# A change to a kernel

A Trainium2 kernel in raw Bass. Each change is traced through the code before it is run; then its result is given, and at the end why.

## The inputs

From the reference program:

~~~python
kernel_name = 'mk_sandwich_d1_jaxref_r4_a225a8'
_drawn_inputs = setup_inputs
def setup_inputs(seed: int=0):
    np.random.seed(seed)
    _w = jnp.asarray
    def _L0_attn_setup():
        import jax, jax.numpy as jnp
        import numpy as np
        import math
        B, N, D, H = (8, 1024, 256, 16)
        DH = D // H
        key = jax.random.key(seed)
        k1, k2, k3, k4 = jax.random.split(key, 4)
        s = 1.0 / math.sqrt(D)
        return {'x': jax.random.normal(k1, (B, N, D), dtype=jnp.float32), 'Wqk': jax.random.normal(k2, (D, D), dtype=jnp.float32) * s, 'Wv': jax.random.normal(k3, (D, D), dtype=jnp.float32) * s, 'Wo': jax.random.normal(k4, (D, D), dtype=jnp.float32) * s, 'tau': jnp.ones((H, 1, 1), dtype=jnp.float32)}
    _L0_attn_in = _L0_attn_setup()
    def _L0_ffn_setup():
        import jax, jax.numpy as jnp
        import numpy as np
        import math
        D_MODEL = 256
        D_FF = 1024
        NUM_EXPERTS = 8
        NUM_SHARED = 1
        E_ROUTED = NUM_EXPERTS - NUM_SHARED
        TOP_K = 2
        CAP_FACTOR = 1.25
        B, S = (4, 512)
        T = B * S
        CAPACITY = math.ceil(CAP_FACTOR * T * TOP_K / E_ROUTED)
        SHARED_SCALE = 1.0
        def _layernorm(x, g, b, eps=1e-05):
            mu = jnp.mean(x, axis=-1, keepdims=True)
            var = jnp.mean((x - mu) ** 2, axis=-1, keepdims=True)
            return (x - mu) * jax.lax.rsqrt(var + eps) * g + b
        key = jax.random.key(seed)
        ks = jax.random.split(key, 10)
        s = 0.02
        return {'x': jax.random.normal(ks[0], (B, S, D_MODEL), dtype=jnp.float32), 'ln_g': jnp.ones((D_MODEL,), jnp.float32), 'ln_b': jnp.zeros((D_MODEL,), jnp.float32), 'Wr': jax.random.normal(ks[1], (D_MODEL, E_ROUTED), jnp.float32) * s, 'W1': jax.random.normal(ks[2], (E_ROUTED, D_MODEL, D_FF), jnp.float32) * s, 'W3': jax.random.normal(ks[3], (E_ROUTED, D_MODEL, D_FF), jnp.float32) * s, 'W2': jax.random.normal(ks[4], (E_ROUTED, D_FF, D_MODEL), jnp.float32) * s, 'W1s': jax.random.normal(ks[5], (D_MODEL, D_FF), jnp.float32) * s, 'W3s': jax.random.normal(ks[6], (D_MODEL, D_FF), jnp.float32) * s, 'W2s': jax.random.normal(ks[7], (D_FF, D_MODEL), jnp.float32) * s}
    _L0_ffn_in = _L0_ffn_setup()
    _d = {'L0_attn_x': _L0_attn_in['x'], 'L0_attn_Wqk': _L0_attn_in['Wqk'], 'L0_attn_Wv': _L0_attn_in['Wv'], 'L0_attn_Wo': _L0_attn_in['Wo'], 'L0_attn_tau': _L0_attn_in['tau'], 'L0_ffn_ln_g': _L0_ffn_in['ln_g'], 'L0_ffn_ln_b': _L0_ffn_in['ln_b'], 'L0_ffn_Wr': _L0_ffn_in['Wr'], 'L0_ffn_W1': _L0_ffn_in['W1'], 'L0_ffn_W3': _L0_ffn_in['W3'], 'L0_ffn_W2': _L0_ffn_in['W2'], 'L0_ffn_W1s': _L0_ffn_in['W1s'], 'L0_ffn_W3s': _L0_ffn_in['W3s'], 'L0_ffn_W2s': _L0_ffn_in['W2s']}
    _x0 = _d['L0_attn_x']
    _d['L0_attn_x'] = jax.random.normal(jax.random.fold_in(jax.random.key(seed), 1), (4, 2048, 256), dtype=_x0.dtype)
    del _x0
    return _d
def setup_inputs(seed=0):
    import zlib
    import numpy as np
    out = dict(_drawn_inputs(seed))
    spreads = {'L0_attn_tau': (1.0, 0.2), 'L0_ffn_ln_g': (1.0, 0.2), 'L0_ffn_ln_b': (0.0, 0.1)}
    factors = {}
    for name, (base, spread) in spreads.items():
        noise = np.random.default_rng([zlib.crc32(name.encode()), seed]).standard_normal(out[name].shape)
        drawn = base * np.exp(spread * noise) if base else spread * noise
        out[name] = jnp.asarray(drawn.astype(out[name].dtype))
    for name, factor in factors.items():
        out[name] = (out[name] * factor).astype(out[name].dtype)
    return out
~~~

## The kernel

This version passes the check below. Parts that the changes do not touch are left out, as marked.

~~~python
from contextlib import ExitStack
import numpy as np
import concourse.bass as bass
from concourse import mybir
ALU = mybir.AluOpType
ACT = mybir.ActivationFunctionType
AX = mybir.AxisListType
F32 = mybir.dt.float32
F32R = mybir.dt.float32r
BF16 = mybir.dt.bfloat16
I32 = mybir.dt.int32
U32 = mybir.dt.uint32
P = 128
EPS = 1e-5
BIG = 3.0e38
OPEN = 4
TOP_K = 2
NOMINAL_TOKENS = 4 * 512
class Chain:
    def __init__(self, eng, sem, base):
        self.eng, self.sem, self.base, self.n = eng, sem, base, 0
    def step(self, ins):
        self.n += 1
        ins.then_inc(self.sem, 1)
# ... lines 25 to 29 left out
def sandwich_kernel(nc, x_in, Wqk, Wv, Wo, tau, ln_g, ln_b, Wr, W1, W3, W2, W1s, W3s, W2s, x_turned, out):
    B, N, D = x_in.shape
# ... lines 32 to 34 left out
    KC = D // P
    HB = P // DH
    F = W1s.shape[1]
    FM = F // P
    E = Wr.shape[1]
    CAP = -(-int(NOMINAL_TOKENS * TOP_K * 5) // (4 * E))
    GT = 4
    GW = GT * P
    NT = T // P
    NG = T // GW
    GB = N // GW
    TB = N // P
    ST = -(-CAP // P)
    LASTW = CAP - (ST - 1) * P
    HELD = 2
    FIRST = NG - HELD
    HALF = ST // 2
    UW = D + 2
    TOK, GAP = D, D + 1
# ... lines 54 to 75 left out
    with ExitStack() as ctx:
        def sb(name, shape, dt=F32):
            return ctx.enter_context(nc.sbuf_tensor("sb_" + name, shape, dt))
        def sem(name):
            return ctx.enter_context(nc.semaphore(name))
        bank = [ctx.enter_context(nc.psum_tensor(f"bank{i}", [P, 512], F32)) for i in range(8)]
        ident = sb("ident", [P, P])
        ones = sb("ones", [P, P])
        zrow = sb("zrow", [P, D])
        onesb = sb("onesb", [P, P], BF16)
        earlier = sb("earlier", [P, P], BF16)
        headmask = sb("headmask", [P, HB, DH])
        slot = sb("slot", [P, ST])
        row1 = sb("row1", [P, E * ST])
        rank = sb("rank", [P, E])
        tokid = sb("tokid", [P, NT])
# ... lines 92 to 99 left out
        gcol = sb("gcol", [P, KC])
        bcol = sb("bcol", [P, KC])
# ... lines 102 to 112 left out
        ln_o = sb("ln_o", [P, GT, D])
        xnorm = [xn, ln_o]
        x2 = sb("x2", [P, 2, GT, D])
# ... lines 116 to 124 left out
        hfull = sb("hfull", [P, KC, GW])
        h_hi = sb("h_hi", [P, 2, KC, GW], F32R)
        h_lo = sb("h_lo", [P, 2, KC, GW], F32R)
# ... lines 128 to 131 left out
        flat_h = lambda a: a[:, :, :].rearrange("p k n -> p (k n)")
        stage_first = [rowsf[:, 0:GT * D], rowsf[:, GT * D:2 * GT * D], flat4(ysb[:, 0, :, :])]
# ... lines 134 to 139 stand in the diff
                  by_tile(rowsf[:, 0:GT * D]), by_tile(rowsf[:, GT * D:2 * GT * D])]
        last_y = [xin[:, 0, :, :], xin[:, 1, :, :], xn[:, :, :], hr[:, :, :].rearrange("p k (t d) -> p (k t) d", d=D),
# ... lines 142 to 150 left out
        stB = sb("stB", [P, GT, 6])
        mvB = sb("mvB", [P, GT, 2])
# ... lines 153 to 155 left out
        st2 = sb("st2", [P, GT, 6])
        mv2 = sb("mv2", [P, GT, 2])
        ve2 = sb("ve2", [P, GT])
        rstd2 = sb("rstd2", [P, GT])
# ... lines 160 to 198 left out
        vec_in = sem("vec_in")
        tau_in = sem("tau_in")
        const_ok = sem("const_ok")
# ... lines 202 to 208 left out
        xn_ok = sem("xn_ok")
# ... lines 210 to 215 left out
        m_chain = sem("m_chain")
        m_pe = sem("m_pe")
# ... lines 218 to 223 stand in the diff
        b_rstd = sem("b_rstd")
        b_nb = sem("b_nb")
        lno_ok = sem("lno_ok")
        xres_in = [sem(f"xres_in{i}") for i in range(2)]
        x2_ok = sem("x2_ok")
# ... lines 229 to 231 left out
        u_ok = sem("u_ok")
        sent = [sem(f"sent{i}") for i in range(GB)]
        ut_ps = sem("ut_ps")
        hT_ok = sem("hT_ok")
# ... lines 236 to 252 left out
        w_hi = sem("w_hi")
        w_lo = sem("w_lo")
# ... lines 255 to 261 left out
        hhi_ok = sem("hhi_ok")
        hlo_ok = sem("hlo_ok")
# ... lines 264 to 285 left out
        NCONST = 21
        H_LOADS = 16 * (GB - 1)
        MA, MP, MD = 6, 6, 5
        PIECES = 6
# ... lines 290 to 296 left out
        def shared_chunk(b, j, wide=False):
            c = Chunk(b * GB + j, (j + HELD) % 2, 0, [P] * GT, b * H_LOADS + 16 * j, PIECES, wide=wide)
            c.stored = b * (8 * GB) + 16 * (j // 2)
            return c
# ... lines 301 to 320 left out
        def held_chunks(body, between=lambda place: None):
# ... lines 322 to 327 left out
        def piece(j, wset, stage):
            if j < 4:
                return wup_hi[wset][:, j // 2, j % 2, :], wup_lo[wset][:, j // 2, j % 2, :], stage[j % 3]
            m0 = (j - 4) * (FM // 2)
            return (wdn_hi[wset][:, m0:m0 + FM // 2, :], wdn_lo[wset][:, m0:m0 + FM // 2, :],
                    stage[j % 3].rearrange("p (m d) -> p m d", d=D))
# ... lines 334 to 337 left out
        BEFORE = 56
        END = 2 * FM * FIRST
        schedule = [[] for _ in range(BEFORE + END)]
        def put(b, origin, q, names):
            for name, at in names:
                schedule[BEFORE + origin + at].append((name, b, q))
        X_STEPS = (("x_stats", 0), ("x_norm", 3), ("x_high", 4), ("x_part", 5), ("x_gram", 7))
        T_STEPS = (("x_turned", (13, 16, 18, 20)), ("x_keep", (16, 18, 21, 23)), ("x_low", (17, 19, 22, 24)))
# ... lines 346 to 352 stand in the diff
                   ("u_norm", 9), ("u_turn0", 11), ("u_turn1", 12), ("u_route", 14), ("u_copy", 15))
        O_NAMES = [name for name, _ in O_STEPS]
        R_NAMES = ("r_top", "r_next", "u_count", "u_slot", "u_place")
        def put_routing(b, origin, pairs, firsts):
            for pair in range(2):
                put(b, origin, pair, zip(R_NAMES, pairs[pair]))
            for q in range(GB):
                put(b, origin, q, [(f"u_send{t}", firsts[q] + t) for t in range(GT)])
        for name, places in X_FIRST_AT:
            for q, at in enumerate(places):
# ... lines 363 to 378 stand in the diff
        put(0, 0, 0, [("h_first", -5)])
        put_routing(0, 0, ((8, 8, 11, 11, 12), (21, 23, 26, 27, 28)), (13, 17, 33, 37))
        X_AT, MIX_AT = (None, 14, 72, 131), (None, 46, 105, 164)
        for b in range(1, B):
            put(b, X_AT[b] - 8 if b > 1 else 0, 0, [("x_first", 0)])
# ... lines 384 to 393 left out
        for j in range(PIECES):
            put(B - 1, 0, j, [("w_next", 157 if j < 3 else 181 + 2 * j), ("w_high", 182 + 2 * j), ("w_low", 184 + 2 * j)])
        put(B - 1, 0, 0, [("indices", 200)])
        def o_bank(b, q):
# ... lines 398 to 403 stand in the diff
                    steps[name](b, q)
        CLEARS = 32 // CLEAR
        block = ctx.enter_context(nc.Block())
        @block.sync
        def _(sp):
            for k in range(2):
                sp.dma_start(x2[:, k, :, :], x_t[k]).then_inc(xres_in[k], 16)
# ... lines 411 to 414 left out
            def load_piece(w, j, up, dn, stage):
                if not (isinstance(w, int) and w == 0 and j < 3):
                    sp.wait_ge(w_lo, w * PIECES + (j - 2))
                    sp.sem_inc(sp_go, 1)
                if j < 4:
                    src = up[j // 2][(j % 2) * P:(j % 2 + 1) * P, :]
                    dst = stage[j % 3]
                else:
                    half = FM // 2
                    src = dn.rearrange("(m p) d -> p m d", p=P)[:, (j - 4) * half:(j - 3) * half, :]
                    dst = stage[j % 3].rearrange("p (m d) -> p m d", d=D)
                sp.dma_start(dst, src).then_inc(stage_in[j % 3], 16)
            def load_x(b, q):
                sp.dma_start(xin[:, q % 2, :, :], x_t[b * GB + q]).then_inc(x_in_s[q % 2], 16)
# ... lines 429 to 435 stand in the diff
                sp.sem_inc(sp_go, 1)
                sp.dma_start(turned_at(b, q), xT_t[b][:, :, q * GW:(q + 1) * GW]).then_inc(xT_in[q], 16)
# ... lines 438 to 442 left out
            def next_x(b, q):
                if b > 0 and q < 2:
                    sp.wait_ge(xn_ok, OPEN + b * GB + (q + 1))
                    sp.sem_inc(sp_go, 1)
                    load_x(b, q + 2)
            def load_res(b, q):
                sp.wait_ge(u_ok, OPEN + b * GB + (q - 1 if q >= 2 else 0))
# ... lines 450 to 452 left out
                sp.dma_start(x2[:, q % 2, :, :], x_t[b * GB + q]).then_inc(xres_in[q % 2], 16)
# ... lines 454 to 457 left out
            def store_x2(b, q):
                sp.wait_ge(x2_ok, OPEN + b * GB + (q + 1))
                sp.sem_inc(sp_go, 1)
                sp.dma_start(x2_t[b * GB + q], x2[:, q % 2, :, :]).then_inc(x2_out[q % 2], 16)
# ... lines 462 to 484 left out
            steps = {"x_turned": load_turned, "x_first": first_x, "x_norm": next_x, "m_dots": first_res, "u_stats": store_x2, "u_turn0": next_res,
                     "u_turn1": store_h, "clear": clear, "w_load": w_load, "w_next": w_next}
            def load_h(b, j):
# ... lines 488 to 495 left out
                sp.dma_start(flat_h(hfull), hT_d[n]).then_inc(h_in, 16)
# ... lines 497 to 501 left out
            def weight(dst, src, done):
                sp.dma_start(dst if dst is tsb else dst[:, :, :],
                             src.rearrange("(k p) n -> p k n", p=P)).then_inc(done, 16)
# ... lines 505 to 517 left out
            with nc.allow_non_contiguous_dma(reason="vectors of 256 values"):
                for dst, src in ((gcol, ln_g), (bcol, ln_b)):
                    sp.dma_start(dst[:, :], src.rearrange("(k p) -> p k", p=P)).then_inc(vec_in, 16)
                for h in range(HB):
                    src = tau.rearrange("(k h) a b -> (a b) h k", h=HB)[:, h, :]
                    sp.dma_start(taus[h * DH:(h + 1) * DH, :], src.broadcast_to([DH, KC])).then_inc(tau_in, 16)
            sp.wait_ge(const_ok, NCONST)
            for place in range(-BEFORE, 0):
                attend(steps, place)
# ... lines 527 to 533 stand in the diff
                    attend(steps, 2 * FM * n + place)
            for n in range(FIRST):
# ... lines 536 to 542 left out
            def load_held(h):
                sp.wait_ge(hlo_ok, held_chunk(h).n)
                sp.dma_start(flat_h(hfull), hT_d[FIRST + h]).then_inc(h_in, 16)
# ... lines 546 to 557 left out
            sp.wait_ge(w_lo, PIECES * (E + 2))
# ... lines 559 to 576 left out
        def _(pool):
            v = nc.gpsimd
            n_const = [0]
            def made(ins, settle=False):
                n_const[0] += 1
                ins.then_inc(const_ok, 1)
                if settle:
                    pool.wait_ge(const_ok, n_const[0])
# ... lines 585 to 606 left out
            made(v.affine_select(out=earlier[:, :], in_=onesb[:, :], compare_op=ALU.is_ge, fill=0.0, base=-1,
# ... lines 608 to 610 left out
            made(v.affine_select(out=headmask[:, :, :], in_=headmask[:, :, :], compare_op=ALU.is_ge, fill=0.0,
                                 base=0, pattern=[[-DH, HB], [0, DH]], channel_multiplier=1), True)
# ... lines 613 to 630 stand in the diff
            def o_rstd(b, q):
                pool.wait_ge(b_var, b * GB + (q + 1))
                v.tensor_tensor(rstdB[:, :], veB[:, :], mhalf[:, :], ALU.pow).then_inc(b_rstd, 1)
            def u_rstd(b, q):
                pool.wait_ge(b_var2, b * GB + (q + 1))
                v.tensor_tensor(rstd2[:, :], ve2[:, :], mhalf[:, :], ALU.pow).then_inc(b_rstd2, 1)
            def u_send(t):
                def step(b, q):
                    if t == 0:
                        pool.wait_ge(r_slot, OPEN + b * 2 + (q // 2 + 1))
                        if isinstance(b, int) and b == 0 and q == 0:
                            for k in range(2):
                                pool.wait_ge(none_in[k], 16 * CLEARS // 2)
                        if q > 1:
                            pool.wait_ge(sent[q - 2], b * SENT + SENT)
                        else:
                            pool.wait_ge(sent[q + 2], b * SENT)
                        pool.sem_inc(pool_go, 1)
                    for c in range(2):
                        pool.indirect_dma_start(sent_d, bass.IndirectOffsetOnAxis(ap=sendto[:, q, t, c:c + 1], axis=0),
# ... lines 651 to 657 stand in the diff
            def gather(e, part):
                if not (isinstance(e, int) and e == 0):
                    pool.wait_ge(gathered[part], e * (16 * HALF))
                pool.sem_inc(pool_go, 1)
                v.tensor_copy(gcur[:, part, :], gidx[:, bass.ds(e * ST + part * HALF, HALF)]).then_inc(g_cur, 1)
# ... lines 663 to 736 left out
        def _(act_e):
            s = nc.scalar
            def x_high(b, q):
                act_e.wait_ge(xn_ok, OPEN + b * GB + (q + 1))
                act_e.wait_ge(g_done, OPEN + b * GB + q - 1)
                s.activation(xx[q % 2][:, :, 0, :], xnorm[q % 2][:, :, :], ACT.Copy).then_inc(xhi_ok, 1)
            def x_keep(b, q):
                cols = slice(q * GW, (q + 1) * GW)
                act_e.wait_ge(xT_in[q], 16 * (b + 1))
                act_e.wait_ge(o_ok, OPEN + (b - 1) * GB + (q + 1))
                s.activation(xT_hi[:, :, cols], turned_at(b, q), ACT.Copy).then_inc(xthi_ok, 1)
            def m_step(dst, src, ready, count, func=ACT.Copy):
                def step(b, q):
                    act_e.wait_ge(ready, b * (MP if ready is m_pe else MD) + count)
                    s.activation(dst, src, func).then_inc(m_act, 1)
                return step
            def m_gram(b, q):
                act_e.wait_ge(g_done, OPEN + b * GB + GB)
                act_e.wait_ge(x2_ok, OPEN + b * GB)
                if b == 0:
                    s.activation(gf[:, 0, :], bank[4][:, 0:D], ACT.Copy).then_inc(m_act, 1)
                    return
                s.activation(gs[:, 0, :], bank[4][:, :], ACT.Copy)
                s.activation(gs[:, 1, P:2 * D], bank[5][:, P:2 * D], ACT.Copy).then_inc(m_act, 1)
# ... lines 761 to 764 left out
            def o_apply(b, q):
                act_e.wait_ge(b_nb, b * GB + (q + 1))
                act_e.wait_ge(x2_ok, OPEN + b * GB + q)
# ... lines 768 to 776 stand in the diff
                        act_e.wait_ge(vec_in, 48)
                    if q == 0:
                        act_e.wait_ge(hlo_ok, b * GB)
                    else:
                        act_e.wait_ge(h_out, OPEN + b * H_LOADS + 16 * (q - 1))
                    s.activation((hfull if q == 0 else hr)[:, k, :], bank[6 + k][:, :], ACT.Identity,
                                 scale=gcol[:, k:k + 1], bias=bcol[:, k:k + 1]).then_inc(hT_ok, 1)
                return step
            tflat = flat4(tsb)
            steps = {"x_high": x_high, "x_keep": x_keep, "m_gram": m_gram,
                     "m_keep_t": m_step(tflat, bank[4][:, :], m_pe, 2), "m_keep_s": keep_s,
                     "m_exp": m_step(lc[:, :, :], lc[:, :, :], m_dve, 3, ACT.Exp),
# ... lines 789 to 791 left out
            def prep(c, k):
                if c.expert is not None:
                    act_e.wait_ge(ht_ps, OPEN + c.x * 2 + (k + 1))
                    act_e.wait_ge(hlo_ok, c.n)
                    s.activation(hfull[:, k, 0:c.w], bank[7][:, 0:c.w], ACT.Identity,
                                 scale=gcol[:, k:k + 1], bias=bcol[:, k:k + 1]).then_inc(hf_ok, 1)
                if k == KC - 1:
                    if c.expert is not None:
                        act_e.wait_ge(hf_ok, c.x * 2 + 2)
                    elif c.held or c.n % GB:
                        act_e.wait_ge(h_in, c.landed)
                    else:
                        act_e.wait_ge(hT_ok, OPEN + c.n * 2 + 2)
                    if not (isinstance(c.n, int) and c.n == 0):
                        act_e.wait_ge(b_ps, OPEN + (c.n - 1) * FM)
                    s.activation(h_hi[:, c.slot, :, 0:c.w], hfull[:, :, 0:c.w], ACT.Copy).then_inc(hhi_ok, 1)
            def high_piece(w, j, wset, stage):
                if j == 0:
                    if isinstance(w, int) and w == 1:
                        act_e.wait_ge(o_ok, OPEN + NG)
                        act_e.wait_ge(g_done, OPEN + NG)
                    elif not (isinstance(w, int) and w == 0):
                        act_e.wait_ge(dn_done, OPEN + w * (2 * FM) + FM * (FIRST - 4))
                hi, lo, src = piece(j, wset, stage)
# ... lines 816 to 821 left out
            def take_y(c):
                act_e.wait_ge(dn_done, OPEN + c.n * FM + FM)
                if c.expert is None:
# ... lines 825 to 828 left out
                    else:
                        act_e.wait_ge(y_out[c.slot], OPEN + c.stored)
                    for h in range(2):
                        ins = s.activation(flat4(ysb[:, c.slot, 2 * h:2 * h + 2, :]), bank[2 + h][:, :], ACT.Copy)
                else:
                    act_e.wait_ge(y_out[c.slot], OPEN + 16 * stored(c.slot))
                    act_e.wait_ge(ysb_free[c.slot], c.expert + 1)
# ... lines 836 to 841 left out
            def body(prev, c, nxt, between=lambda place: None):
                for m in range(FM):
# ... lines 844 to 848 left out
                    s.activation(act[:, m % 2, 0:c.w], a[:, 0:c.w], ACT.Silu).then_inc(silu_ok, 1)
# ... lines 850 to 852 left out
                    elif prev is not None:
                        high(prev, FM - 1)
                    if m in (4, 5) and nxt is not None:
                        prep(nxt, m - 4)
                    between(2 * m + 1)
# ... lines 858 to 864 stand in the diff
            for prev, c, nxt in first_chunks():
                body(prev, c, nxt, lambda place: attend(steps, 2 * FM * c.n + place))
            def body_and_weights(prev, c, nxt):
                def weights(place):
                    if place in WEIGHTS_AT and c.slot == 1:
                        high_piece(c.expert + 2, WEIGHTS_AT.index(place), 1 - c.wset, stage_later)
                body(prev, c, nxt, weights)
            routed_chunks(act_e, body_and_weights)
            def last_norm(g, half):
# ... lines 874 to 876 left out
                for t in range(2 * half, 2 * half + 2):
                    ins = s.activation(y[:, t, :], y[:, t, :], ACT.Identity,
                                       scale=t_scale[g % 3][:, t:t + 1], bias=t_bias[g % 3][:, t:t + 1])
                if half == 1:
                    ins.then_inc(t_act, 1)
            def last_pass(place):
                at = place - place % 2 - 2
# ... lines 884 to 892 left out
        def _(pe):
            t_ = nc.tensor
# ... lines 895 to 926 left out
            def m_times_wqk(b, q):
# ... lines 928 to 939 left out
            def m_dots(b, q):
# ... lines 941 to 946 left out
            def m_rowdiag(b, q):
                pe.wait_ge(m_dve, b * MD + 2)
                t_.matmul(bank[5][:, 0:KC * P], ones[:, :], hr[:, 0, KC * P:2 * KC * P],
                          start=True, stop=True).then_inc(m_pe, 1)
            def m_times_wo(b, q):
                pe.wait_ge(m_dve, b * MD + 4)
# ... lines 953 to 955 left out
            def m_times_wv(b, q):
# ... lines 957 to 963 left out
            def o_mix(b, q):
                if q == 0:
                    pe.wait_ge(m_dve, b * MD + MD)
                pe.wait_ge(xtlo_ok, b * GB + (q + 1))
                if not (isinstance(b, int) and b == 0):
                    pe.wait_ge(lno_ok, OPEN + b * GB + q)
                elif q > 1:
                    pe.wait_ge(lno_ok, OPEN + (1 if q == 2 else 3))
                for t in range(GT):
                    o = bank[o_bank(b, q) + t // 2][:, (t % 2) * D:(t % 2 + 1) * D]
                    cols = slice(q * GW + t * P, q * GW + (t + 1) * P)
# ... lines 975 to 983 stand in the diff
                        if q == GB - 1:
                            pe.wait_ge(r_read, OPEN + b * 2 + 1)
                    else:
                        pe.wait_ge(lg_ok, OPEN + b * GB + q)
                    for t in range(GT):
                        ins = t_.transpose(bank[6 + k][:, t * P:(t + 1) * P], u[q][:, t, k * P:(k + 1) * P], ident[:, :])
                    ins.then_inc(ut_ps, 1)
                return step
            def u_route(b, q):
                pe.wait_ge(hT_ok, OPEN + b * (2 * GB) + (2 * q + 2))
                if b == 0 and q == 0:
                    pe.wait_ge(vec_in, 48)
# ... lines 996 to 1001 left out
            def u_count(b, pair):
                pe.wait_ge(r_oh, b * 2 + (pair + 1))
                if pair == 0:
                    pe.wait_ge(hT_ok, OPEN + b * (2 * GB) + 5)
                else:
                    pe.wait_ge(hT_ok, OPEN + b * (2 * GB) + 2 * GB)
# ... lines 1008 to 1016 left out
            steps = {"x_gram": x_gram, "m_turn": m_turn,
# ... lines 1018 to 1020 left out
            def turn(c, k):
                if k == 0:
                    pe.wait_ge(gathered[c.slot], c.landed)
                if not (isinstance(c.x, int) and c.x == 0 and k == 0):
                    pe.wait_ge(hf_ok, c.x * 2 + k)
                for t, w in enumerate(c.widths):
                    ins = t_.transpose(bank[7][:, t * P:t * P + w], rows[0:w, c.slot, t, k * P:(k + 1) * P],
# ... lines 1028 to 1041 stand in the diff
                                    k == 0, k == KC - 1)
                    ins.then_inc(full, 1)
            def down(c, m):
                pe.wait_ge(alo_ok, OPEN + c.n * FM + (m + 1))
                if m == 0:
                    pe.wait_ge(y_sb, OPEN + c.n)
                    if isinstance(c.n, int) and c.n == 0:
                        pe.wait_ge(lno_ok, OPEN + 2)
                        pe.wait_ge(w_lo, c.opening)
# ... lines 1051 to 1057 left out
            def body(prev, c, nxt, between=lambda place: None):
                first_wide = c.wide and prev is not None and not prev.wide
                for m in range(FM):
# ... lines 1061 to 1068 left out
                    between(2 * m + 1)
            pe.wait_ge(const_ok, NCONST)
            pe.wait_ge(wv_in, 16)
            for k in range(KC):
                for c in range(KC):
# ... lines 1074 to 1081 stand in the diff
            held_chunks(body)
            for m in (FM - 2, FM - 1):
                down(held_chunk(HELD - 1), m)
        @block.vector
# ... lines 1086 to 1093 stand in the diff
                for t in range(GT):
                    ins = v.bn_aggr(mv_[:, t, :], st_[:, t, :])
                ch.link(ins)
            def x_from(b, q):
                return x2[:, q, :, :] if b == 0 and q < 2 else xin[:, q % 2, :, :]
            def x_stats(b, q):
                if b == 0 and q < 2:
                    dve.wait_ge(xres_in[q], 16)
# ... lines 1102 to 1106 left out
                v.tensor_scalar(veX[:, q, :], mvX[:, q % 2, :, 1], EPS, None, ALU.add).then_inc(a_var, 1)
            def x_norm(b, q):
# ... lines 1109 to 1119 left out
                ins.then_inc(xn_ok, 1)
            def x_low(b, q):
# ... lines 1122 to 1153 left out
            def m_logits(b, q):
# ... lines 1155 to 1168 left out
                ins.then_inc(m_dve, 1)
            def m_softmax(b, q):
# ... lines 1171 to 1177 left out
                for k in range(KC):
                    own = lc[:, k, :].rearrange("p (a e) -> p a e", a=1).broadcast_to([P, HB, DH])
                    ins = v.tensor_tensor(sD[:, k, :].rearrange("p (h e) -> p h e", e=DH), headmask[:, :, :],
                                          own, ALU.mult)
                ins.then_inc(m_dve, 1)
            def m_low(b, q):
                flat = lambda t: t.rearrange("p k d -> p (k d)")
                dve.wait_ge(m_act, OPEN + b * MA + 6)
                v.tensor_tensor(flat(m_lo[:, :, :]), bank[4][:, :], flat(m_hi[:, :, :]).bitcast(F32),
# ... lines 1187 to 1194 stand in the diff
                dve.wait_ge(b_rstd, b * GB + (q + 1))
                v.scalar_tensor_tensor(out=nbiasB[:, :], in0=mvB[:, :, 0], scalar=-1.0, in1=rstdB[:, :],
                                       op0=ALU.mult, op1=ALU.mult).then_inc(b_nb, 1)
            def x_part(b, q):
# ... lines 1199 to 1212 stand in the diff
                dve.wait_ge(b_rstd2, g + 1)
                if not (isinstance(b, int) and b == 0):
                    dve.wait_ge(sent[q], b * SENT)
                    dve.wait_ge(ut_ps, OPEN + g * 2 - 2 * (GB - 1))
                elif q in (1, 2):
                    dve.wait_ge(w_lo, PIECES)
                elif q == 0:
                    dve.wait_ge(m_pe, MP)
                else:
# ... lines 1222 to 1230 stand in the diff
                dve.wait_ge(lg_ps, OPEN + g + 1)
                v.tensor_copy(lg[:, q % 2 * GT:(q % 2 + 1) * GT, :], logits).then_inc(lg_ok, 1)
# ... lines 1233 to 1240 left out
            def r_top(b, pair):
# ... lines 1242 to 1244 left out
                v.scalar_tensor_tensor(out=lg[:, :, :], in0=oh[:, :, 0, :], scalar=-BIG, in1=lg[:, :, :],
                                       op0=ALU.mult, op1=ALU.add).then_inc(r_top_ok, 1)
            def r_next(b, pair):
# ... lines 1248 to 1250 left out
                for q in (2 * pair, 2 * pair + 1):
                    cut = slice(q % 2 * GT, (q % 2 + 1) * GT)
# ... lines 1253 to 1262 left out
            def u_place(b, pair):
# ... lines 1264 to 1276 left out
                ch.link(v.tensor_reduce(pos[:, :, :], place_of[:, :, :, :], AX.X, ALU.add))
                ch.step(v.tensor_copy(sendto[:, 2 * pair:2 * pair + 2, :, :].rearrange("p q t c -> p (q t) c"),
                                      pos[:, :, :]))
                ch.settle()
                dve.sem_inc(r_slot, 1)
# ... lines 1282 to 1288 stand in the diff
                dve.wait_ge(w_hi, w * PIECES + (j + 1))
                v.tensor_tensor(lo, src, hi.bitcast(F32), ALU.subtract).then_inc(w_lo, 1)
            def prep(c):
                if c.expert is not None:
                    par = 1 - c.wset
                    dve.wait_ge(gathered[c.slot], c.landed)
                    if not (isinstance(c.expert, int) and c.expert < 2):
                        dve.wait_ge(added[c.slot], c.expert * (16 * HALF) - 16 * HALF)
                    v.tensor_copy(scur[:, par, c.slot, :], rows[:, c.slot, 0:HALF, TOK]).then_inc(e_dst, 1)
                dve.wait_ge(hhi_ok, c.n + 1)
                if not (isinstance(c.n, int) and c.n == 0):
                    dve.wait_ge(b_ps, OPEN + (c.n - 1) * FM)
                v.tensor_tensor(h_lo[:, c.slot, :, 0:c.w], hfull[:, :, 0:c.w],
                                h_hi[:, c.slot, :, 0:c.w].bitcast(F32), ALU.subtract).then_inc(hlo_ok, 1)
            def low(c, m):
                dve.wait_ge(ahi_ok, c.n * FM + (m + 1))
                dve.wait_ge(dn_done, OPEN + c.n * FM + (m - 3))
                v.tensor_tensor(act_lo[:, m % 4, 0:c.w], act[:, m % 2, 0:c.w],
                                act_hi[:, m % 4, 0:c.w].bitcast(F32), ALU.subtract).then_inc(alo_ok, 1)
            def gates(c):
# ... lines 1309 to 1318 left out
                v.scalar_tensor_tensor(out=gate[:, par, c.slot, :], in0=gdif[:, :], scalar=1.0, in1=grec[:, :],
                                       op0=ALU.add, op1=ALU.mult).then_inc(e_gate, 1)
            def body(prev, c, nxt, between=lambda place: None):
                for m in range(FM):
# ... lines 1323 to 1326 left out
                    v.tensor_tensor(act[:, m % 2, 0:c.w], bank[(4 if c.wide and m % 2 else 0) + 1][:, 0:c.w],
                                    act[:, m % 2, 0:c.w], ALU.mult).then_inc(act_ok, 1)
# ... lines 1329 to 1331 left out
                    elif prev is not None:
                        low(prev, FM - 1)
                    if m == 6 and nxt is not None:
# ... lines 1335 to 1346 stand in the diff
                ch = Chain(dve, i_chain, 0)
                over_s = lambda a: a.rearrange("p (e a) -> p e a", a=1).broadcast_to([P, E, ST])
                flat = lambda a: a.rearrange("p e s -> p (e s)")
                slots = slot[:, :].rearrange("p (a s) -> p a s", a=1).broadcast_to([P, E, ST])
                ch.step(v.tensor_scalar(shift[:, :], carry[:, 0, :], -1.0, float(E * ROOM), ALU.mult, ALU.add))
# ... lines 1352 to 1366 left out
            def last_stats(g):
                y = last_y[g % TY]
                dve.wait_ge(t_y[g % TY], 16 * (g // TY + 1))
                if g >= FIRST:
                    dve.wait_ge(y_sb, OPEN + NCH - HELD + (g - FIRST) + 1)
                    v.tensor_tensor(flat4(y), flat4(y), flat4(ysb[:, (g - FIRST) % 2, :, :]), ALU.add).then_inc(t_sum, 1)
                    dve.wait_ge(t_sum, g - FIRST + 1)
# ... lines 1374 to 1376 left out
                v.tensor_scalar(veA[:, :], mv[:, :, 1], EPS, None, ALU.add).then_inc(t_var, 1)
# ... lines 1378 to 1393 left out
            def last_pass(place):
                at = place - place % 2
# ... lines 1396 to 1425 left out
~~~

## The check

Each version is built for the chip and then run in the instruction-level simulator with its race detector on. The run must end, and the outputs must be finite and agree with the reference within bounds. A version can fail by a data race, a semaphore race, a deadlock, NaN or inf, wrong values, a read of memory that it has not written, or a refusal by the build. The simulator fills memory that was never written with NaN and refuses most reads of bytes that still belong to an earlier tile.

## Change 1, to the kernel above

~~~diff
--- before.py
+++ after.py
@@ -134,6 +134,7 @@
         stage_later = [flat4(xin[:, 0, :, :]), flat4(xin[:, 1, :, :]), flat4(xn[:, :, :])]
         turned_at = lambda b, q: ((hfull[:, :, :], act[:, :, :])[q] if b == 0 and q < 2 else
                                   xin[:, q % 2, :, :].rearrange("p t d -> p (t d)").rearrange("p (k n) -> p k n", k=KC))
+        nothing = sb("nothing", [P, 1])
         center = ysb[:, 1, 0:KC, :]
         TX, TY = 6, 6
         last_x = [x2[:, 0, :, :], x2[:, 1, :, :], ln_o[:, :, :], by_tile(own[:, 0:GT * D]),
@@ -218,6 +219,12 @@
         m_act = sem("m_act")
         m_dve = sem("m_dve")
         o_ok = sem("o_ok")
+        o_half = sem("o_half")
+        lno_half = sem("lno_half")
+        x2_half = sem("x2_half")
+        u_half = sem("u_half")
+        first_hi = sem("first_hi")
+        first_lo = sem("first_lo")
         b_chain = sem("b_chain")
         u_chain = sem("u_chain")
         b_var = sem("b_var")
@@ -346,7 +353,7 @@
         M_STEPS = ("m_gram", "m_turn", "m_sym", "m_times_wqk", "m_keep_t", "m_dots", "m_keep_s", "m_diag", "m_rowdiag",
                    "m_logits", "m_exp", "m_softmax", "m_times_wo", "m_keep_n", "m_times_wv", "m_high", "m_low")
         X_FIRST_AT = (("x_stats", (8, 9, 11, 13)), ("x_norm", (10, 12, 14, 15)), ("x_gram", (10, 12, 14, 15)),
-                      ("x_turned", (14, 14, 14, 15)), ("x_keep", (16, 18, 24, 28)), ("x_low", (19, 24, 38, 44)))
+                      ("x_turned", (14, 14, 14, 15)), ("x_keep", (16, 18, 24, 26)), ("x_low", (19, 20, 34, 34)))
         M_FIRST_AT = (20, 22, 23, 24, 25, 26, 27, 28, 30, 31, 32, 33, 34, 35, 36, 36, 37)
         M_AT_PLACES = (0, 1, 1, 2, 2, 3, 3, 4, 5, 5, 6, 7, 8, 8, 9, 9, 10)
         O_STEPS = (("o_mix", 0), ("o_stats", 1), ("o_norm", 3), ("o_apply", 3), ("o_add", 5), ("u_stats", 7),
@@ -363,16 +370,17 @@
                 put(0, -BEFORE, q, [(name, at)])
         put(0, -BEFORE, 0, zip(M_STEPS, M_FIRST_AT))
         put(0, -BEFORE, 0, [("scale_taus", 25)])
-        for j, at in enumerate((17, 19, 32, 32, 37, 37)):
+        for j, at in enumerate((17, 19, 19, 29, 33, 34)):
             put(0, -BEFORE, j, [("w_first", at)])
-        for j, at in enumerate((19, 24, 33, 33, 37, 42)):
+        for j, at in enumerate((19, 24, 24, 34, 38, 38)):
             put(0, -BEFORE, j, [("w_first_low", at)])
-        for j, at in ((3, 21), (4, 22), (5, 30)):
+        for j, at in ((3, 21), (4, 22), (5, 23)):
             put(0, -BEFORE, j, [("w_load", at)])
-        for k, at in enumerate((21, 22, 23, 24, 31, 32, 50, 54)):
+        for k, at in enumerate((21, 23, 24, 31, 42, 46, 50, 54)):
             put(0, -BEFORE, k, [("clear", at)])
+        put(0, -BEFORE, 0, [("silu_ready", 38)])
         for q, places in enumerate(((-14, -13, -12, -12, -11, -10, -8, -7, -6, 1, 2),
-                                    (-13, -7, -6, -4, -3, -1, 1, 3, 4, 6, 7),
+                                    (-13, -4, -3, -3, -1, 0, 2, 4, 5, 7, 8),
                                     (-9, 0, 2, 2, 4, 6, 8, 9, 10, 12, 13),
                                     (5, 7, 9, 9, 11, 12, 14, 15, 16, 18, 19))):
             put(0, 0, q, zip(O_NAMES, places))
@@ -398,6 +406,8 @@
             return 2 if isinstance(b, int) and b == 0 and q == 1 else 4
         WEIGHTS_AT = (1, 3, 5, 7, 9, 11)
         LOW_BEHIND = 2
+        def opens(b, q):
+            return b == 0 and q == 0
         def attend(steps, place):
             for name, b, q in schedule[BEFORE + place]:
                 if name in steps:
@@ -429,7 +439,7 @@
             def load_turned(b, q):
                 if b == 0 and q < 2:
                     return
-                if q > 1:
+                if b > 0 and q > 1:
                     sp.wait_ge(xtlo_ok, b * GB + (q - 1))
                     sp.sem_inc(sp_go, 1)
                 sp.wait_ge(xn_ok, OPEN + b * GB + (q % 2 + 3))
@@ -527,7 +537,7 @@
             def shared_places(n):
                 b, j = n // GB, n % GB
                 for place in range(2 * FM):
-                    if place == (5 if n == 0 else 2) and j < GB - 1 and n + 1 < FIRST:
+                    if place == (6 if n == 0 else 2) and j < GB - 1 and n + 1 < FIRST:
                         load_h(b, j + 1)
                     if place == 6 and n > 0:
                         store_y(*divmod(n - 1, GB))
@@ -613,18 +623,6 @@
             made(v.affine_select(out=headmask[:, :, :], in_=headmask[:, :, :], compare_op=ALU.is_ge, fill=0.0,
                                  base=DH - 1, pattern=[[DH, HB], [0, DH]], channel_multiplier=-1))
             assert n_const[0] == NCONST
-            def low_piece(w, j, wset, stage):
-                hi, lo, src = piece(j, wset, stage)
-                pool.wait_ge(w_hi, w * PIECES + (j + 1))
-                v.tensor_tensor(lo, src, hi.bitcast(F32), ALU.subtract).then_inc(w_lo, 1)
-            def first_low(b, j):
-                if j == 0:
-                    pool.wait_ge(xn_ok, OPEN + GB)
-                elif j == 1:
-                    pool.wait_ge(m_dve, 1)
-                elif j == 2:
-                    pool.wait_ge(m_dve, 4)
-                low_piece(0, j, 0, stage_first)
             def x_rstd(b, q):
                 pool.wait_ge(a_var, b * GB + (q + 1))
                 v.tensor_tensor(rstdX[:, q % 2, :], veX[:, q, :], mhalf[:, :], ALU.pow).then_inc(a_rstd, 1)
@@ -651,7 +649,6 @@
                                                 u[q][:, t, :], None).then_inc(sent[q], 16)
                 return step
             steps = {"x_stats": x_rstd, "o_stats": o_rstd, "u_stats": u_rstd,
-                     "w_first_low": first_low,
                      "u_send0": u_send(0), "u_send1": u_send(1), "u_send2": u_send(2), "u_send3": u_send(3)}
             for place in range(-BEFORE, END):
                 attend(steps, place)
@@ -768,9 +765,13 @@
                 for t in range(GT):
                     ins = s.activation(ln_o[:, t, :], bank[o_bank(b, q) + t // 2][:, (t % 2) * D:(t % 2 + 1) * D],
                                        ACT.Identity, scale=rstdB[:, t:t + 1], bias=nbiasB[:, t:t + 1])
+                    if opens(b, q) and t == 1:
+                        ins.then_inc(lno_half, 1)
                 ins.then_inc(lno_ok, 1)
             def u_keep(k):
                 def step(b, q):
+                    if opens(b, q) and k == 1:
+                        return
                     act_e.wait_ge(ut_ps, OPEN + b * (2 * GB) + (2 * q + k + 1))
                     act_e.wait_ge(lg_ps, OPEN + b * GB + q)
                     if b == 0 and q == 0:
@@ -858,7 +859,16 @@
             act_e.wait_ge(wvT_ps, 1)
             s.activation(wvT[:, :, :].rearrange("p k d -> p (k d)"), bank[6][:, :], ACT.Copy).then_inc(wvT_ok, 1)
             steps["w_first"] = lambda b, j: high_piece(0, j, 0, stage_first)
-            steps["h_first"] = lambda b, q: prep(shared_chunk(0, 0), KC - 1)
+            def h_first(b, q):
+                slot = shared_chunk(0, 0).slot
+                s.activation(h_hi[:, slot, 0, :], hfull[:, 0, :], ACT.Copy).then_inc(first_hi, 1)
+                act_e.wait_ge(hT_ok, OPEN + 2)
+                s.activation(h_hi[:, slot, 1, :], hfull[:, 1, :], ACT.Copy).then_inc(hhi_ok, 1)
+            def silu_ready(b, q):
+                act_e.wait_ge(const_ok, NCONST)
+                s.activation(nothing[:, :], ones[:, 0:1], ACT.Silu)
+            steps["h_first"] = h_first
+            steps["silu_ready"] = silu_ready
             for place in range(-BEFORE, 0):
                 attend(steps, place)
             steps["w_high"] = lambda b, j: high_piece(1, j, 1, stage_later)
@@ -975,9 +985,24 @@
                     for k in range(KC):
                         ins = three(o, xT_hi[:, k, cols], xT_lo[:, k, cols], m_hi[:, k, :], m_lo[:, k, :],
                                     k == 0, k == KC - 1)
+                    if opens(b, q) and t == 1:
+                        ins.then_inc(o_half, 1)
                 ins.then_inc(o_ok, 1)
+            def first_turn(k):
+                if k == 0:
+                    pe.wait_ge(u_half, 1)
+                    for c in range(KC):
+                        for t in range(GT // 2):
+                            t_.transpose(bank[6 + c][:, t * P:(t + 1) * P], u[0][:, t, c * P:(c + 1) * P], ident[:, :])
+                    pe.wait_ge(u_ok, OPEN + 1)
+                for t in range(GT // 2, GT):
+                    ins = t_.transpose(bank[6 + k][:, t * P:(t + 1) * P], u[0][:, t, k * P:(k + 1) * P], ident[:, :])
+                ins.then_inc(ut_ps, 1)
             def u_turn(k):
                 def step(b, q):
+                    if opens(b, q):
+                        first_turn(k)
+                        return
                     if k == 0:
                         pe.wait_ge(u_ok, OPEN + b * GB + (q + 1))
                         pe.wait_ge(hT_ok, OPEN + b * (2 * GB) + 2 * q)
@@ -1028,14 +1053,20 @@
                                        ident[0:w, 0:w])
                 ins.then_inc(ht_ps, 1)
             def up(c, m, first_wide):
-                if m == 0:
+                opening = isinstance(c.n, int) and c.n == 0 and m == 0
+                if opening:
+                    pe.wait_ge(first_lo, 1)
+                    pe.wait_ge(w_lo, 4)
+                elif m == 0:
                     pe.wait_ge(hlo_ok, c.n + 1)
-                    pe.wait_ge(w_lo, 4 if isinstance(c.n, int) and c.n == 0 else c.opening)
+                    pe.wait_ge(w_lo, c.opening)
                 back = 1 if c.wide and not (first_wide and m == 0) else 0
                 for which, freed, full in ((0, silu_ok, a_ps), (1, act_ok, b_ps)):
                     o = bank[(4 if c.wide and m % 2 else 0) + which][:, 0:c.w]
                     pe.wait_ge(freed, OPEN + c.n * FM + (m - back))
                     for k in range(KC):
+                        if opening and k == 1:
+                            pe.wait_ge(hlo_ok, 1)
                         wh = wup_hi[c.wset][:, which, k, m * P:(m + 1) * P]
                         wl = wup_lo[c.wset][:, which, k, m * P:(m + 1) * P]
                         ins = three(o, wh, wl, h_hi[:, c.slot, k, 0:c.w], h_lo[:, c.slot, k, 0:c.w],
@@ -1074,8 +1105,19 @@
                     ins = t_.matmul(bank[6][:, k * D:(k + 1) * D], tsb[:, c, k * P:(k + 1) * P], center[:, c, :],
                                     start=(c == 0), stop=(c == KC - 1))
             ins.then_inc(wvT_ps, 1)
+            def keep_clock(step, n):
+                def paced(b, q):
+                    step(b, q)
+                    for _ in range(n.get((b, q), 0)):
+                        t_.matmul(bank[0][:, 0:P], onesb[:, :], onesb[:, :], start=True, stop=True)
+                return paced
+            opening_steps = dict(steps)
+            for name, n in (("m_times_wqk", {(0, 0): 5}), ("m_dots", {(0, 0): 10}), ("m_rowdiag", {(0, 0): 60}),
+                            ("m_times_wo", {(0, 0): 5}), ("m_times_wv", {(0, 0): 12}), ("o_mix", {(0, 1): 25, (0, 2): 35}),
+                            ("u_turn1", {(0, 0): 36})):
+                opening_steps[name] = keep_clock(steps[name], n)
             for place in range(-BEFORE, 0):
-                attend(steps, place)
+                attend(opening_steps, place)
             for prev, c, nxt in first_chunks():
                 body(prev, c, nxt, lambda place: attend(steps, 2 * FM * c.n + place))
             routed_chunks(pe, body)
@@ -1086,8 +1128,9 @@
         def _(dve):
             v = nc.vector
             SQ = float(np.sqrt(np.float32(N)))
-            def stats(ch, src, st_, mv_):
+            def stats(ch, src, st_, mv_, between=lambda t: None):
                 for t in range(GT):
+                    between(t)
                     ins = v.bn_stats(st_[:, t, :], src(t))
                 ch.link(ins)
                 dve.sem_inc(dve_go, 1)
@@ -1187,8 +1230,12 @@
                                 ALU.subtract).then_inc(m_dve, 1)
             def o_stats(b, q):
                 ch = Chain(dve, b_chain, (b * GB + q) * 2)
-                dve.wait_ge(o_ok, OPEN + b * GB + (q + 1))
-                stats(ch, lambda t: bank[o_bank(b, q) + t // 2][:, (t % 2) * D:(t % 2 + 1) * D], stB, mvB)
+                def half(t):
+                    if opens(b, q) and t == 0:
+                        dve.wait_ge(o_half, 1)
+                    if t == (GT // 2 if opens(b, q) else 0):
+                        dve.wait_ge(o_ok, OPEN + b * GB + (q + 1))
+                stats(ch, lambda t: bank[o_bank(b, q) + t // 2][:, (t % 2) * D:(t % 2 + 1) * D], stB, mvB, half)
                 v.scalar_tensor_tensor(out=veB[:, :], in0=veX[:, q, :], scalar=EPS, in1=mvB[:, :, 1],
                                        op0=ALU.mult, op1=ALU.add).then_inc(b_var, 1)
             def o_norm(b, q):
@@ -1199,14 +1246,24 @@
                 dve.wait_ge(xhi_ok, OPEN + (b - 1) * GB + (q + 1))
                 v.tensor_tensor(xx[q % 2][:, :, 1, :], xnorm[q % 2][:, :, :], xx[q % 2][:, :, 0, :].bitcast(F32),
                                 ALU.subtract).then_inc(xlo_ok, 1)
+            def add_half(h):
+                dve.wait_ge((lno_half, lno_ok)[h], (1, OPEN + 1)[h])
+                cut = slice(2 * h, 2 * h + 2)
+                v.tensor_tensor(x2[:, 0, cut, :], ln_o[:, cut, :], x2[:, 0, cut, :], ALU.add).then_inc((x2_half, x2_ok)[h], 1)
+                dve.wait_ge((x2_half, x2_ok)[h], (1, OPEN + 1)[h])
             def o_add(b, q):
+                if opens(b, q):
+                    dve.wait_ge(xres_in[0], 16)
+                    return
                 dve.wait_ge(lno_ok, OPEN + b * GB + (q + 1))
                 dve.wait_ge(xres_in[q % 2], b * (16 * (GB // 2)) + 16 * (q // 2 + 1))
                 v.tensor_tensor(x2[:, q % 2, :, :], ln_o[:, :, :], x2[:, q % 2, :, :], ALU.add).then_inc(x2_ok, 1)
             def u_stats(b, q):
                 ch = Chain(dve, u_chain, (b * GB + q) * 2)
-                dve.wait_ge(x2_ok, OPEN + b * GB + (q + 1))
-                stats(ch, lambda t: x2[:, q % 2, t, :], st2, mv2)
+                if not opens(b, q):
+                    dve.wait_ge(x2_ok, OPEN + b * GB + (q + 1))
+                stats(ch, lambda t: x2[:, q % 2, t, :], st2, mv2,
+                      lambda t: add_half(t // 2) if opens(b, q) and t % 2 == 0 else None)
                 v.tensor_scalar(ve2[:, :], mv2[:, :, 1], 1.0 + EPS, EPS * EPS, ALU.mult, ALU.add).then_inc(b_var2, 1)
             def u_norm(b, q):
                 g = b * GB + q
@@ -1222,9 +1279,19 @@
                     for k in range(2):
                         dve.wait_ge(none_in[k], 16 * CLEARS // 2)
                 for t in range(GT):
-                    v.tensor_scalar(u[q][:, t, 0:D], x2[:, q % 2, t, :], mv2[:, t, 0:1], rstd2[:, t:t + 1],
-                                    ALU.subtract, ALU.mult)
-                v.tensor_copy(u[q][:, :, TOK], tokid[:, bass.ds(g * GT, GT)]).then_inc(u_ok, 1)
+                    ins = v.tensor_scalar(u[q][:, t, 0:D], x2[:, q % 2, t, :], mv2[:, t, 0:1], rstd2[:, t:t + 1],
+                                          ALU.subtract, ALU.mult)
+                    if opens(b, q) and t % 2:
+                        ins.then_inc((u_half, u_ok)[t // 2], 1)
+                ins = v.tensor_copy(u[q][:, :, TOK], tokid[:, bass.ds(g * GT, GT)])
+                if not opens(b, q):
+                    ins.then_inc(u_ok, 1)
+            def first_keep(b, q):
+                if opens(b, q):
+                    dve.wait_ge(ut_ps, OPEN + 2)
+                    dve.wait_ge(vec_in, 48)
+                    v.tensor_scalar(hfull[:, 1, :], bank[7][:, :], gcol[:, 1:2], bcol[:, 1:2],
+                                    ALU.mult, ALU.add).then_inc(hT_ok, 1)
             R_STEPS, S_STEPS = 9, 8
             def u_copy(b, q):
                 g = b * GB + q
@@ -1282,7 +1349,7 @@
             steps = {"x_stats": x_stats, "x_norm": x_norm, "x_part": x_part, "x_low": x_low, "o_add": o_add,
                      "m_turn": m_sum, "m_sym": m_sym, "m_diag": m_diag, "m_logits": m_logits,
                      "m_softmax": m_softmax, "m_low": m_low, "o_stats": o_stats, "o_norm": o_norm,
-                     "u_stats": u_stats, "u_norm": u_norm, "u_copy": u_copy, "r_top": r_top, "r_next": r_next,
+                     "u_stats": u_stats, "u_norm": u_norm, "u_turn1": first_keep, "u_copy": u_copy, "r_top": r_top, "r_next": r_next,
                      "u_slot": u_slot, "u_place": u_place}
             def low_piece(w, j, wset, stage):
                 hi, lo, src = piece(j, wset, stage)
@@ -1335,12 +1402,19 @@
                         prep(nxt)
                     between(2 * m + 1)
             def scale_taus(b, q):
+                dve.wait_ge(const_ok, NCONST)
                 dve.wait_ge(tau_in, 16 * HB)
                 v.tensor_scalar(taus[:, :], taus[:, :], 1.0 / SQ, None, ALU.mult).then_inc(tau_ok, 1)
                 dve.wait_ge(tau_ok, 1)
             steps["scale_taus"] = scale_taus
-            steps["h_first"] = lambda b, q: prep(shared_chunk(0, 0))
-            dve.wait_ge(const_ok, NCONST)
+            def h_first(b, q):
+                slot = shared_chunk(0, 0).slot
+                for k, (ready, done) in enumerate(((first_hi, first_lo), (hhi_ok, hlo_ok))):
+                    dve.wait_ge(ready, 1)
+                    v.tensor_tensor(h_lo[:, slot, k, :], hfull[:, k, :], h_hi[:, slot, k, :].bitcast(F32),
+                                    ALU.subtract).then_inc(done, 1)
+            steps["h_first"] = h_first
+            steps["w_first_low"] = lambda b, j: low_piece(0, j, 0, stage_first)
             for place in range(-BEFORE, 0):
                 attend(steps, place)
             def indices(b, q):
~~~

### Trace

1. The hunks in order.
 - `nothing` [P,1] in SBUF: 4 bytes per partition.
 - Six semaphores: `o_half`, `lno_half`, `x2_half`, `u_half`, `first_hi`, `first_lo`.
 - Schedule: the `x_keep` place for q=3, the `x_low` places for q=1..3, `w_first`, `w_first_low`, `w_load`, `clear`, a new `silu_ready`, the O places for q=1.
 - `opens(b,q)`, true only for (0,0).
 - `load_turned`: the wait on `xtlo_ok` now needs b>0.
 - `load_h` moves from place 5 to 6 for n=0.
 - Pool: `low_piece` and `first_low` removed.
 - ACT: `lno_half`; `u_keep(1)` skipped for the opening; `h_first` split; `silu_ready`.
 - PE: `o_half`, `first_turn`, split waits in `up`, dummy matmuls into `bank[0]`.
 - DVE: split `o_stats`, `add_half`, `u_half`, `first_keep`, `h_first`, `w_first_low`; the `const_ok` wait moves into `scale_taus`.

2. `load_turned` for b=0, q=2,3. The destination is `turned_at(0,q)` = `xin[:, q % 2]`, since only q<2 use `hfull` and `act`. Before, q=2 waited `xtlo_ok` >= 1 and q=3 waited >= 2. Those counts protect `hfull` (q=0) and `act` (q=1), not `xin`. What must be finished with `xin[:,0]` is `x_norm` on token group 2, and `x_from(0,q)` reads `x2` for q<2 and `xin` for q>=2. The wait kept is `xn_ok >= OPEN + q%2 + 3`: 3 for q=2, 4 for q=3. That is exactly the norm of groups 2 and 3. The `x_stats` reads precede `x_norm` on DVE. The removed `sem_inc(sp_go,1)` feeds no count that is printed. Closed.

3. Stage buffers and weights. Pieces j use `stage[j % 3]`; `load_piece` for w=0, j>=3 waits `w_lo >= j-2`, so j=3 needs 1, j=4 needs 2, j=5 needs 3. All six increments now come from DVE in the order j=0..5, one engine, so counts mean pieces. The removed Pool waits were `xn_ok >= OPEN+GB`, `m_dve >= 1`, `m_dve >= 4`. What did they guard? `low_piece` writes `wup_lo[0]`, which may alias buffers used by the opening x and m steps. On DVE, j=0 is at place 19 and `x_norm` for q=3 at 15, so that norm was issued before it on the same engine. For j=1 and j=2, place 24: DVE's `m_turn` is at 22 and `m_sym` at 23, so `m_dve` >= 1 was issued on the same engine. `m_dve` >= 4 is the softmax at 33, while j=2 now runs at 24. Is `wup_lo` piece 2 aliased with `hr`, `sD` or another buffer in the m chain? The declarations of `wup_hi` and `wup_lo` are in omitted lines 102-112. Piece 2 is `wup_*[0][:,1,0,:]`.

4. The same question for the ACT side: `w_first` j=2 moves from 32 to 19, and j=3 from 32 to 29. ACT `high_piece` j=0 with w=0 takes no wait at all; its later `src` wait is in omitted lines. `hi` piece 2 written at 19 precedes `m_gram` at 20. The deciding allocations of `wup_hi` and `wup_lo` are left out; the moves of the high and low pieces are consistent with each other, as `wait_ge(w_hi, j+1)` precedes every low piece. The old `m_dve >= 4` may equally have been port pacing for Pool, since a Pool elementwise op can contend with DVE per the Trainium skill's SBUF page. No printed alias contradicts the move.

5. Deadlock over stage order. ACT at 29 does `w_first` 3, needing load 3, which SP issues at place 21 after `w_lo >= 1` (DVE place 19, `w_hi` 1 from ACT place 17). Load 4, at 22, needs `w_lo` 2 (DVE 24, ACT 19). Load 5, at 23, needs `w_lo` 3 (DVE 24, ACT 19). SP sits in order, with `clear` at 21, 23, 24 and so on behind it. SP's `x_turned` is at 14, 14, 14, 15, before. DVE at 24 needs only ACT at 19. DVE between holds `x_low` q=0 at 19, needing `x_keep` at 16, and q=1 at 20, needing ACT at 18. DVE `m_sym` at 23 needs PE's `m_turn`, and through it ACT `m_gram` at 20. ACT at 18 and 19 precede it. No cycle. DVE `w_first_low` 3 at 34 needs ACT at 29; 4 and 5 at 38 need ACT at 33 and 34. ACT 33 includes `m_exp`, whose place is 32, which needs DVE 31. Closed.

6. `x_low` q=2 and q=3 at 34, before the low pieces and softmax at 33: ACT `x_keep` at 24 and 26 need `xT_in`. SP's loads at 14 and 15 need `xn_ok` 3 and 4, issued at DVE 14 and 15. Fine. `hfull` (turned q=0) is read by `x_low` 0 at 19 and `act` by `x_low` 1 at 20. The later `hfull` writes come after `o_mix`, which waits `xtlo_ok`, so they follow through the chain. `act`'s first Silu write follows `a_ps`, after `w_lo >= 4`, DVE place 34. Closed.

7. `xin` used by `turned_at` for q=2,3 against other writers: `next_x` returns for b=0 here, and `stage_later` pieces come in batch 3. For `first_x` of batch 1, SP's waits are in omitted lines; the old `xtlo_ok` wait for q=2,3 concerned groups 0 and 1 only, so nothing there rested on it.

8. `const_ok` on DVE moves to place 25, `scale_taus`. Do DVE steps at places 8..24 read constants? `x_stats` uses none; `m_sum` and `m_sym` are partly hidden; `m_diag` is at 28 or later. `x_norm` uses rstd from Pool, whose `x_rstd` comes after all constants in Pool program order and uses `mhalf`. Pool consecutive instructions are not a barrier between cores, but Pool's own setup is unchanged. DVE could use `ident` in `m_sym`, omitted, at 23: PE waits `const_ok` first and DVE at 22 depends on PE products after it, so constants are complete anyway. Is that edge seen by the race detector? It is transitive through semaphores. Closed. Within place 25 `scale_taus` precedes later uses.

9. Opening `o_mix` (0,0), `bank[4]` and `bank[5]`. Tiles t=0,1 are in `bank[4]`, with `o_half` on the last. DVE reads `bank[4]` while PE writes `bank[5]`: different banks. Then t=2 waits `o_ok >= OPEN+1`. ACT's `o_apply` waits `b_nb`, after all stats. Its t=1 increments `lno_half` and t=3 `lno_ok`. ACT completes in FIFO order, as the Trainium skill's PSUM page says its queue is strict FIFO. Closed.

10. `add_half(0)` waits `lno_half`, adds rows 0,1 in place into `x2[:,0]`, increments `x2_half` and waits for it before `bn_stats`; half 1 does the same with `x2_ok`, reaching OPEN+1 once. `x2_ok` keeps its total. `o_add` only waits `xres_in[0]` 16; `xres_in` has had 16 from the first load, and the next increment on index 0 comes from `load_res` q=2, after `u_ok` >= OPEN + 1. `ln_o` is overwritten by (0,1) `o_apply`, which waits `x2_ok >= OPEN+1`; both halves are done by then. Closed. `store_x2` waits the same count.

11. `u_norm` (0,0): t=1 increments `u_half`, t=3 `u_ok`, and the `TOK` copy carries no increment. Who reads column TOK? `u_send` (0,0) waits `r_slot`, raised by DVE after `u_place` settles its chain. The copy precedes that on DVE, but the Trainium skill's DVE page warns that DRAIN is not a visibility fence for the immediately next op; here later DVE increments on completion come after many instructions on a FIFO queue. `u_send` for q=0 also sends column GAP. Does the detector accept in-order completion on DVE? The existing code rests on it: four `tensor_scalar` writes were signalled by a copy alone. Also `load_res` waits `u_ok`; it overwrites `x2[:,0]`, read in `u_norm` by the `tensor_scalar` ops only, done by t=3. `tokid` is constant. Closed.

12. `first_turn(0)` transposes t=0,1 into `bank[6]` and `bank[7]`, then waits `u_ok` and completes t=2,3 in `bank[6]`; k=1 completes `bank[7]`. The earlier wait for k=0 in u_turn was `hT_ok >= OPEN+0`, trivially true for (0,0). The one for k=1 was `lg_ok >= OPEN + 0`, which is trivial too, and `r_read` is waited only for k=0 and q == GB - 1. Earlier users of banks 6 and 7 are `wvT`, `m_*` and whichever; does ACT or DVE still read them? `m_high` and `m_low` use `bank[4]`; `u_half` follows `o_ok`, so all m reads are past.

13. `hT_ok` has two producers now: ACT for k=0 (after `ut_ps` OPEN+1) and DVE `first_keep` for k=1. Waits at OPEN+2 need both, but is there any wait at OPEN+1 that either could meet? ACT's `h_first` waits OPEN+2; its read of `hfull[:,0]` follows its own write without a wait. `u_turn1` for k=0..., hidden. Is ACT k=0's write to `hfull[:,0]` fenced for the immediate same-engine read in `h_first`? In schedule order: `u_turn0` at -7 or so, `u_turn1` returns, `h_first` at -5. Reads after an own write on ACT without a semaphore: the skill warns for DVE with stale data in the shifted tail and scalar operands; plain streaming same-position reads are used elsewhere in this code (`act`-style in-place `m_exp`). `o_apply` (0,1) is scheduled at -4 or later, so `h_first` directly follows `u_keep(0)`. `take_y` style code does not show a precedent. The printed neighbour on DVE, `v.tensor_copy` in `u_norm`, does not either.

14. Semaphore-order test for `hT_ok`: ACT's k=0 and DVE's k=1 increments are unordered, and the next increments come from ACT (0,1), after `ut_ps` OPEN+3 and PE's `hT_ok >= OPEN+2`. So both precede. Waiters at OPEN+2 only, counts whole. `first_keep` writes `hfull[:,1]` on DVE where ACT used to; the ACT guard on it was `hlo_ok >= 0`. Closed.

15. `h_first`: ACT gives `first_hi` then `hhi_ok`; DVE waits `first_hi` 1, reads `hfull[:,0]`, and waits `hhi_ok` 1 for k=1. PE `up` waits `first_lo`, `w_lo` 4, then `hlo_ok` 1 before k=1. For `which`=1, k=0 is already covered. `load_h` into `hfull` for n=0 waits `hlo_ok`, hidden, after both halves on FIFO DVE. Closed. The wait on `hlo_ok` 1 sits inside an open accumulation group, which is harmless.

16. Dummy matmuls: `bank[0]`, bf16, 128 columns, start=True. Is `bank[0]` live? `o_bank(0,1)` is 2; `bank[0]` first serves `up` at place 0. Could x_gram, x steps or r/lg use `bank[0]`? `m_gram` reads `bank[4]`/`bank[5]`; `m_keep_t` reads `bank[4]`. `opening_steps` runs only for places below 0. For (0,1) at -4, (0,2) at -9 and `u_turn1` (0,0) they precede the first `up`. `onesb` is constant and `const_ok` is waited. The logits bank is unprinted.

17. `silu_ready` reads `ones` and writes `nothing`, with no other reader. `u_norm` for q in (1,2) waits `w_lo >= PIECES`; DVE produces them at 38, before -13+56=43. Order holds.

18. Nothing printed fails. The riskiest new access is ACT's `h_first` reading `hfull[:,0]` straight after its own write, with DVE's `first_hi` handoff behind it; ACT's strict FIFO orders it. The early pieces 2 at 19 and 24, whose aliases are hidden, are the other residue. The forecast is a pass with some risk.

Verdict before the run: it passes the check (chance of passing: 66 in 100).

### Result

The version failed with a data race.

~~~text
RaceCondition: Single-core race (core 0)
READ(sb_hfull) without proper synchronization with prior op WRITE(sb_hfull) which is Activation instruction #23, but this READ is only synchronized with Activation instructions through #22.
Prior Instruction I-1808 : ACT Activation wait:S[hlo_ok]>=0 out=[dt.float32@sb_hfull_set:[[1024, 128], [1, 512]]] in=[dt.float32@bank6_set:[[512, 128], [1, 512]], dt.float32@sb_bcol_set:[[2, 128], [1, 1]], dt.float32@sb_gcol_set:[[2, 128], [1, 1]], 0] func=ActivationFunctionType.Identity  update:S[hT_ok]++1
Current Instruction I-1809 : ACT Activation out=[dt.float32r@sb_h_hi_set:[[2048, 128], [1, 512]]] in=[dt.float32@sb_hfull_set:[[1024, 128], [1, 512]], 0, 1, 0] func=ActivationFunctionType.Copy  update:S[first_hi]++1
~~~

## Trying a fix

The message names ACT I-1809, the `h_first` copy of `hfull[:, 0, :]` that raises `first_hi`. It reads what I-1808, Activation instruction #23, wrote in `u_keep(0)`; ACT is synchronized only through #22. The change placed this copy before `act_e.wait_ge(hT_ok, OPEN + 2)`. Step 13 raised the access, but step 18 wrongly let FIFO order settle it. The read needs the write's completion. A bare wait for `hT_ok >= OPEN + 1` is ambiguous: `first_keep` on DVE waits only for `ut_ps` and `vec_in`, so its increment may be the one counted. Ordering `first_keep` behind `OPEN + 1` makes that count mean ACT's write. Moving the `OPEN + 2` wait forward would also be correct, but would tie the first half's copy to the second half.

~~~diff
--- before.py
+++ after.py
@@ -862,4 +862,5 @@
             def h_first(b, q):
                 slot = shared_chunk(0, 0).slot
+                act_e.wait_ge(hT_ok, OPEN + 1)
                 s.activation(h_hi[:, slot, 0, :], hfull[:, 0, :], ACT.Copy).then_inc(first_hi, 1)
                 act_e.wait_ge(hT_ok, OPEN + 2)
@@ -1290,4 +1291,5 @@
                 if opens(b, q):
                     dve.wait_ge(ut_ps, OPEN + 2)
+                    dve.wait_ge(hT_ok, OPEN + 1)
                     dve.wait_ge(vec_in, 48)
                     v.tensor_scalar(hfull[:, 1, :], bank[7][:, :], gcol[:, 1:2], bcol[:, 1:2],
~~~

ACT now waits for #23, and DVE's uncounted increment follows the counted one, so neither new wait is ambiguous. Totals stay the same. `u_keep(0)` at place -7 needs nothing from `first_keep` at -6, and `h_first` comes at -5, so no cycle arises. `first_hi` carries the ordering to DVE's subtraction. The remaining risk is a hidden fault: early weight pieces whose buffers may be shared, or the dummy matmuls in `bank[0]`. Chance of passing: 72 in 100.

The patched version passed the check.

The pass confirms that the reported race is gone; it does not test either wait alone, and the patched version was not run on a chip. The patch cures the fault: ACT waits for its own write, and DVE's wait fixes which increment comes first. It gives up the overlap of `first_keep` with ACT's write of the other half. The places of `u_keep(0)` and of its inputs rest partly on left-out lines.

## Why change 1 failed

The decider is the checker's rule: a same-engine read after a write needs a wait that covers the write, directly or through another engine's increment, or an explicit drain. Before the change, `prep` waited for both halves on `hT_ok` before it copied `hfull`.

Chip harm is unclear. The Trainium skill's VectorE page measures stale same-engine reads on DVE, and its ScalarE case is an accumulator output used as the next `scale`. Its ScalarE page says back-to-back ACTIVATEs overlap by about 93 ns.

The trace in hindsight. Step 13 asked exactly the right question, whether the first write to `hfull` is fenced for the read in `h_first`, then left it without an answer. Step 18 took FIFO issue for completion, although step 13 had itself cited the warning about same-engine reads. Step 13's supposed precedent, `m_exp`, reads `lc` after a wait on `m_dve`, so it shows nothing.

Step 15's read on DVE is a different case. There DVE does wait, on `first_hi`, which the copy raises after the write in ACT's queue. The kernel that passes relies on the same pattern: in `o_apply`, `lno_ok` on the last of four activations stands for all four. In the patched version the copy behind `first_hi` has itself waited for the write.

Step 14 found `hT_ok` sound because every waiter stood at `OPEN + 2`. A wait at `OPEN + 1` breaks that premise, so the patched version had to put the two producers in order.

Step 16 put the `o_mix` of (0,1) at -4; the tuple gives -13. Step 17 used -13 for `u_norm` of (0,1); the seventh entry is 2, place 58 in the schedule, still after 38. Step 6 put `x_low` for q=2 and q=3, at 34, before the softmax at 33; it comes after it, and of the low pieces only 3, 4 and 5 follow it. The conclusions on order of steps 16 and 17 stand, and what step 6 closes does not rest on the slip.

To carry over. When a combined step is split so part of it starts earlier, check that each early read still follows a wait that covers the write it reads, directly or through another engine's increment, even when both are on one engine, where an explicit drain serves too; queue order is not that wait for the checker. If two engines raise that count, put their increments in order before waiting for the first, wait for the full count, or give the early write its own semaphore.
